# A change to a kernel

A Trainium2 kernel in raw Bass. Each change is traced through the code before it is run; then its result is given, and at the end why.

## The inputs

From the reference program:

~~~python
kernel_name = 'mk_gnn_resnorm_d2_gnn_r64_92fd05'
~~~

The reference program's inputs, by name, type and shape:

~~~text
x: float32 [100000, 64]
src: int32 [50000]
dst: int32 [50000]
edge_weight: float32 [50000]
L0_gnn_W1: float32 [64, 64]
L0_gnn_W2: float32 [64, 64]
L0_gnn_b1: float32 [1, 64]
L0_gnn_b2: float32 [1, 64]
L1_gnn_W1p: float32 [64, 64]
L1_gnn_b1p: float32 [64]
L1_gnn_W2p: float32 [64, 64]
L1_gnn_b2p: float32 [64]
L1_gnn_W1u: float32 [128, 64]
L1_gnn_b1u: float32 [64]
L1_gnn_W2u: float32 [64, 64]
L1_gnn_b2u: float32 [64]
~~~

## The kernel

This version passes the check below. Parts that the changes do not touch are left out, as marked.

~~~python
import numpy as np
import concourse.bass as bass
from concourse import mybir
from contextlib import ExitStack
F32 = mybir.dt.float32
I32 = mybir.dt.int32
ALU = mybir.AluOpType
ACT = mybir.ActivationFunctionType
AX_X = mybir.AxisListType.X
P = 128
D = 64
WT = 4
G = 8
R = WT + G
CR = P * G
GH = G // 2
M8 = D + 1
PAD = 640
ZR = 32
JOIN = 4
L2_EPS = 1e-12
LN_EPS = 1e-5
SLOPE = 0.2
RSQRT_SEED = 0x5F3759DF
def wait(eng, sem, n):
    if n > 0:
        eng.wait_ge(sem, n)
def lies(count, i, ring):
    return len(range(i, count, ring))
def gnn_kernel(nc, x, src, dst, edge_weight, w1a, w2a, b1a, b2a, w1p, b1p, w2p, b2p, w1u, b1u, w2u, b2u, out):
    N = x.shape[0]
    E = src.shape[0]
    EC = E // P
    ER = E - EC * P
    NWIN = -(-E // (WT * P))
    TILES = NWIN * WT
    assert EC < TILES
    NCH = -(-N // CR)
    TAIL = N - (NCH - 1) * CR
    TG = next(g for g in range(G, 0, -1) if TAIL % g == 0 and TAIL // g <= P)
    TP = TAIL // TG
    STEPS = max(NWIN, NCH)
    EARLY = 28 * WT
    BEFORE_SCATTER = 3
    SPAN = ((1, 2, 3, 4), tuple(b % JOIN + 1 for b in range(WT)))
    JW = sum(SPAN[1])
    table = nc.dram_tensor("table", (3 * N + PAD, D), F32, kind="Internal").ap()
    state = nc.dram_tensor("state", (2 * N + PAD, D), F32, kind="Internal").ap()
    joins = nc.dram_tensor("joins", (NWIN, JW, P, P), F32, kind="Internal").ap()
    table_rows = table[0:3 * N, :].rearrange("(n a) f -> n (a f)", a=3)
    state_rows = state[0:2 * N, :].rearrange("(n a) f -> n a f", a=2)
    def chunk(rows, c):
        at = c * CR
        p, g = (TP, TG) if c == NCH - 1 else (P, G)
        return rows[at:at + p * g], p, g
    def clearing():
        at = 0
        while at < N:
            left = min(N - at, P * ZR)
            p = next(p for p in range(P, 0, -1) if left % p == 0 and left // p <= ZR)
            yield at, p, left // p
            at += left
    ctx = ExitStack()
    with ctx:
        def sb(name, shape, dt=F32, c=ctx):
            return c.enter_context(nc.sbuf_tensor(name, shape, dt))
        def pb(name, c, banks=1):
            return c.enter_context(nc.psum_tensor(name, [P, 512] if banks == 1 else [P, banks, 512], F32))
        def sem(name, c=ctx):
            return c.enter_context(nc.semaphore(name))
        node = [sb("node_src", [P, TILES], I32), sb("node_dst", [P, TILES], I32)]
        ew = sb("ew", [P, TILES])
        key = [sb(f"key{n}", [P, TILES]) for n in range(2)]
        sidx = [sb(f"sidx{n}", [P, TILES], I32) for n in range(2)]
        ident = sb("ident", [P, P])
        wz = sb("wz", [P, P])
# ... lines 77 to 99 left out
        def first_edges():
            c = ExitStack()
            with c:
                XR, TR, MR = 4, 4, 3
                xg = sb("xg", [P, TILES, D], F32, c)
                xin = [sb(f"xin{s}", [P, G, D], F32, c) for s in range(XR)]
                rows2 = [sb(f"rows2_{s}", [P, G, 2, D], F32, c) for s in range(TR)]
# ... lines 107 to 109 left out
                trash = [sb(f"trash{n}", [P, WT], F32, c) for n in range(2)]
                shift = [sb(f"shift{n}", [P, TILES], F32, c) for n in range(2)]
                before = [sb(f"before{n}", [P, TILES], F32, c) for n in range(2)]
                earlier = sb("earlier", [P, WT * P], F32, c)
                weigh = [[sb(f"weigh{n}_{s}", [P, sum(SPAN[n]) * P], F32, c) for s in range(2)] for n in range(2)]
# ... lines 115 to 117 left out
                sums = [pb(f"sums0_{s}", c) for s in range(2)]
                prepared, masks, loaded, loaded2, keyed, padded, shifted = (sem(q) for q in (
                    "prepared", "masks", "loaded", "loaded2", "keyed", "padded", "shifted"))
                weights_in, zeroed, zeroed3 = sem("weights_in"), sem("zeroed"), sem("zeroed3")
                x_in = [sem(f"x_in{s}") for s in range(XR)]
                built = [sem(f"built{s}") for s in range(TR)]
                meaned, centred, copied = sem("meaned"), sem("centred"), sem("copied_x")
                joined = [sem(f"joined{s}") for s in range(2)]
                rows_up, weighed, counted = sem("rows_up0"), sem("weighed0"), sem("counted0")
                gated, indexed, indexed1 = sem("gated0"), sem("indexed0"), sem("indexed1")
                COARSE = EARLY // WT // 4 * 4
                RING = 12
                def arrival(k):
                    if k < COARSE:
                        return k // 4, 16 * WT * 4
                    pair = (k - COARSE) // 2
                    of = min(2, NWIN - COARSE - 2 * pair)
                    return COARSE // 4 + pair % RING, 16 * WT * (2 * (pair // RING) + of)
                gathered = [sem(f"gathered0_{q}") for q in range(COARSE // 4 + RING)]
                summed, taken, scattered = sem("summed0"), sem("taken0"), sem("scattered0")
                assert NWIN >= NCH
                order = [(0, 0)]
                done = 0
                for k in range(1, NWIN):
                    order.append((0, k))
                    while done < NWIN and (done <= k - 2 if k < BEFORE_SCATTER + 2 else done * NWIN <= k * (NWIN + 1)):
                        order.append((1, done))
                        done += 1
                order += [(1, w) for w in range(done, NWIN)]
                turn = {nk: q for q, nk in enumerate(order)}
                def block_of(n, k, b):
                    at = sum(SPAN[n][0:b])
                    return weigh[n][k % 2][:, at * P:(at + SPAN[n][b]) * P]
                with nc.Block() as block:
                    @block.sync
                    def _(sp):
                        def load_x(c):
                            of, p, g = chunk(x, c)
                            wait(sp, centred, c - XR + 1)
                            wait(sp, copied, c - XR + 1)
                            sp.dma_start(xin[c % XR][0:p, 0:g, :], of.rearrange("(g p) f -> p g f", g=g)).then_inc(x_in[c % XR], 16)
                        def store_rows(c):
                            to, p, g = chunk(table_rows[:, D:3 * D], c)
                            sp.wait_ge(centred, c + 1)
                            sp.wait_ge(copied, c + 1)
                            sp.dma_start(to.rearrange("(g p) f -> p g f", g=g),
                                         rows2[c % TR][0:p, 0:g, :, :].rearrange("p g a f -> p g (a f)")).then_inc(built[c % TR], 16)
                        def clear(rows, at, p, g, done):
                            sp.dma_start(rows[at:at + p * g, :].rearrange("(p g) f -> p g f", g=g), zeros[0:p, 0:g, :]).then_inc(done, 16)
                        sp.wait_ge(prepared, 1)
                        sp.dma_start(node[0][:, 0:EC], src[0:EC * P].rearrange("(p t) -> p t", p=P)).then_inc(loaded, 16)
                        if ER:
                            sp.dma_start(node[0][0:ER, EC:EC + 1], src[EC * P:E].rearrange("(p t) -> p t", t=1)).then_inc(loaded, 16)
                        for t, s in ((node[1], dst), (ew, edge_weight)):
                            sp.dma_start(t[:, 0:EC], s[0:EC * P].rearrange("(p t) -> p t", p=P)).then_inc(loaded2, 16)
                            if ER:
                                sp.dma_start(t[0:ER, EC:EC + 1], s[EC * P:E].rearrange("(p t) -> p t", t=1)).then_inc(loaded2, 16)
                        sp.wait_ge(prepared, 2)
                        pad = zeros[:, 0:PAD // P, :].rearrange("p r f -> p (r f)")
                        sp.dma_start(table[3 * N:3 * N + PAD, :].rearrange("(p r) f -> p (r f)", p=P), pad).then_inc(zeroed3, 16)
                        for c0 in range(XR):
                            load_x(c0)
                        for piece in clearing():
                            clear(table_rows[:, 0:D], *piece, zeroed3)
                        sp.dma_start(state[2 * N:2 * N + PAD, :].rearrange("(p r) f -> p (r f)", p=P), pad).then_inc(zeroed, 16)
                        sp.wait_ge(prepared, 3)
                        for to, of in weight_loads:
                            sp.dma_start(to, of).then_inc(weights_in, 16)
                        later = list(clearing())
                        for c0 in range(NCH):
                            store_rows(c0)
                            if c0 + XR < NCH:
                                load_x(c0 + XR)
                            if c0 % 3 == 2 and c0 // 3 < len(later):
                                clear(state_rows[:, 1, :], *later[c0 // 3], zeroed)
                        for piece in later[(NCH - 3) // 3 + 1:]:
                            clear(state_rows[:, 1, :], *piece, zeroed)
                        for s in range(TR):
                            sp.wait_ge(built[s], 16 * lies(NCH, s, TR))
                        sp.wait_ge(zeroed, 16 * (1 + len(later)))
                        sp.wait_ge(weights_in, 16 * len(weight_loads))
                    @block.gpsimd
                    def _(pool):
                        def gather(i):
                            pool.indirect_dma_start(out=xg[:, i, :], out_offset=None, in_=x[:, :],
                                                    in_offset=bass.IndirectOffsetOnAxis(ap=node[0][:, i:i + 1], axis=0),
                                                    ).then_inc(gathered[arrival(i // WT)[0]], 16)
                        def upto(k):
                            return min(EARLY + (TILES - EARLY) * k // (NWIN - 4), TILES)
                        def scatter(k):
                            pool.wait_ge(taken, k + 1)
                            pool.wait_ge(indexed, k + 1)
                            wait(pool, scattered, 16 * WT * k)
                            for b in range(WT):
                                i = k * WT + b
                                pool.indirect_dma_start(out=table[:, :], out_offset=bass.IndirectOffsetOnAxis(ap=sidx[0][:, i:i + 1], axis=0),
                                                        in_=ms[k % MR][:, b, :], in_offset=None, compute_op=ALU.add,
                                                        ).then_inc(scattered, 16)
                        pool.memset(ident[:, :], 0.0).then_inc(masks, 1)
                        pool.memset(earlier[:, :], 1.0).then_inc(masks, 1)
                        pool.wait_ge(masks, 2)
                        pool.affine_select(out=ident[:, :], in_=ident[:, :], compare_op=ALU.not_equal, fill=1.0, base=0,
                                           pattern=[[-1, P]], channel_multiplier=1).then_inc(masks, 1)
                        pool.affine_select(out=earlier[:, (WT - 1) * P:WT * P], in_=earlier[:, (WT - 1) * P:WT * P],
                                           compare_op=ALU.is_gt, fill=0.0, base=0, pattern=[[-1, P]], channel_multiplier=1
                                           ).then_inc(masks, 1)
                        pool.iota(trash_i[:, :], pattern=[[P, WT]], base=0, channel_multiplier=1).then_inc(masks, 1)
                        pool.wait_ge(loaded, 16 * (1 + (ER > 0)))
                        for i in range(EARLY):
                            gather(i)
                        pool.wait_ge(zeroed3, 16 * (1 + len(list(clearing()))))
                        for k in range(NWIN):
                            scatter(k)
                            for i in range(upto(k), upto(k + 1)):
                                gather(i)
                        pool.wait_ge(scattered, 16 * TILES)
                    @block.tensor
                    def _(pe):
                        def spread_rows(n, k):
                            q = turn[n, k]
                            if k >= 2:
                                pe.wait_ge(counted, turn[n, k - 2] + 1)
                            for b in range(WT):
                                i = k * WT + b
                                last = pe.transpose(rowp[n][k % 2][:, b * P:(b + 1) * P], key[n][:, i:i + 1].to_broadcast([P, P]),
                                                    ident[:, :])
                            last.then_inc(rows_up, 1)
                        def join(k):
                            pe.wait_ge(weighed, turn[0, k] + 1)
                            q, landed = arrival(k)
                            pe.wait_ge(gathered[q], landed)
                            wait(pe, taken, k - 1)
                            for a in range(WT):
                                for b in range(a, WT):
                                    last = pe.matmul(sums[k % 2][:, a * D:(a + 1) * D], block_of(0, k, b)[:, a * P:(a + 1) * P],
                                                     xg[:, k * WT + b, :], start=b == a, stop=b == WT - 1)
                            last.then_inc(summed, 1)
                        pe.wait_ge(masks, 5)
                        pe.wait_ge(padded, 2)
                        for n, k in order:
                            spread_rows(n, k)
                            if n == 0 and k >= 1:
                                join(k - 1)
                        join(NWIN - 1)
                    @block.scalar
                    def _(act):
                        def copy_x(c0):
                            act.wait_ge(x_in[c0 % XR], 16 * (c0 // XR + 1))
                            wait(act, built[c0 % TR], 16 * (c0 // TR))
                            act.activation(rows2[c0 % TR][:, :, 0, :], xin[c0 % XR][:, :, :], ACT.Copy).then_inc(copied, 1)
                        def take(k):
                            act.wait_ge(summed, k + 1)
                            wait(act, scattered, 16 * WT * (k - MR + 1))
                            act.activation(ms[k % MR][:, :, :].rearrange("p a f -> p (a f)"), sums[k % 2][:, 0:WT * D],
                                           ACT.Copy).then_inc(taken, 1)
                        def store_join(w):
                            act.wait_ge(weighed, turn[1, w] + 1)
                            act.dma_start(joins[w].rearrange("b p f -> p b f"), weigh[1][w % 2][:, :].rearrange("p (b f) -> p b f", f=P)
                                          ).then_inc(joined[w % 2], 16)
                        for n, k in order:
# ... lines 278 to 280 left out
                            if k >= 1:
                                take(k - 1)
                            if k < NCH:
                                copy_x(k)
                        take(NWIN - 1)
# ... lines 286 to 288 left out
                    def _(dve):
                        def build(c0):
                            s = c0 % TR
                            dve.wait_ge(x_in[c0 % XR], 16 * (c0 // XR + 1))
                            wait(dve, centred, c0 - 1)
                            dve.tensor_reduce(means[c0 % 2][:, :], xin[c0 % XR][:, :, :], AX_X, ALU.add).then_inc(meaned, 1)
                            wait(dve, built[s], 16 * (c0 // TR))
                            dve.wait_ge(meaned, c0 + 1)
                            dve.scalar_tensor_tensor(
                                out=rows2[s][:, :, 1, :], in0=means[c0 % 2][:, :].rearrange("p (g o) -> p g o", o=1).to_broadcast([P, G, D]),
                                scalar=-1.0 / D, in1=xin[c0 % XR][:, :, :], op0=ALU.mult, op1=ALU.add).then_inc(centred, 1)
                        def equal_rows(n, k):
                            q = turn[n, k]
                            dve.wait_ge(rows_up, q + 1)
                            if n == 0:
                                wait(dve, summed, k - 1)
                            else:
                                wait(dve, joined[k % 2], 16 * (k // 2))
                            for b in range(WT):
                                i, m = k * WT + b, SPAN[n][b]
                                last = dve.tensor_scalar(block_of(n, k, b), rowp[n][k % 2][:, (b + 1 - m) * P:(b + 1) * P],
                                                         key[n][:, i:i + 1], ew[:, i:i + 1], ALU.is_equal, ALU.mult)
                            last.then_inc(weighed, 1)
                            wait(dve, counted, q)
# ... lines 313 to 319 left out
                        def scatter_rows(k):
                            at = slice(k * WT, (k + 1) * WT)
                            dve.wait_ge(counted, turn[0, k] + 1)
                            dve.scalar_tensor_tensor(out=shift[0][:, at], in0=before[0][:, at], scalar=0.0, in1=shift[0][:, at],
                                                     op0=ALU.is_equal, op1=ALU.mult).then_inc(gated, 1)
                            dve.wait_ge(gated, k + 1)
                            dve.tensor_tensor(sidx[0][:, at], shift[0][:, at], trash[0][:, :], ALU.add).then_inc(indexed, 1)
                        def per_tile(t):
                            return t[:, :].rearrange("p (k b) -> p k b", b=WT)
                        for t in node:
                            dve.memset(t[:, EC:TILES], 0)
                        dve.memset(ew[:, EC:TILES], 0.0).then_inc(prepared, 1)
                        dve.memset(zeros[:, :, :], 0.0).then_inc(prepared, 1)
                        for t in (wp1, wp2, wu2, wz):
# ... lines 334 to 336 left out
                        dve.memset(key[0][:, EC:TILES], 3.0 * N)
                        dve.memset(key[1][:, EC:TILES], 2.0 * N + 1).then_inc(keyed, 1)
                        dve.wait_ge(masks, 5)
                        dve.tensor_scalar(trash[0][:, :], trash_i[:, :], 3.0 * N + 1, None, ALU.add)
                        dve.tensor_scalar(trash[1][:, :], trash_i[:, :], 2.0 * N + 2, None, ALU.add).then_inc(keyed, 1)
                        dve.wait_ge(prepared, 3)
                        for h in range(2):
# ... lines 344 to 347 left out
                            dve.memset(cenz[r, D:M8], D ** -0.5)
                        dve.wait_ge(loaded, 16 * (1 + (ER > 0)))
                        dve.wait_ge(loaded2, 32 * (1 + (ER > 0)))
                        dve.wait_ge(keyed, 2)
# ... lines 352 to 371 left out
                        dve.scalar_tensor_tensor(out=shift[1][:, :], in0=before[1][:, :], scalar=0.0, in1=shift[1][:, :],
                                                 op0=ALU.is_equal, op1=ALU.mult).then_inc(indexed1, 1)
                        dve.wait_ge(indexed1, 1)
                        dve.tensor_tensor(per_tile(sidx[1]), per_tile(shift[1]),
                                          trash[1][:, :].rearrange("p (o b) -> p o b", o=1).to_broadcast([P, NWIN, WT]),
                                          ALU.add).then_inc(indexed1, 1)
        def second_edges():
            c = ExitStack()
            with c:
                SB, SY, SW, SM = 6, 4, 3, 3
# ... lines 382 to 404 left out
                HALVES = WT // JOIN
# ... lines 406 to 412 left out
                ROUNDS = NWIN + 6
                def wide(t):
                    return t.rearrange("p (g o) -> p g o", o=1).to_broadcast([P, R, D])
                def banks(t, width):
                    return t[:, :, 0:R // 2 * M8].rearrange("p b (g f) -> p b g f", g=R // 2)[:, :, :, 0:width]
                def halves(t):
                    return t.rearrange("p (b g) f -> p b g f", b=2)
                with nc.Block() as block:
                    @block.sync
                    def _(sp):
                        def load(i):
                            s = i % SB
                            wait(sp, added, i - SB + 1)
                            rows, p, g = chunk(table_rows, i)
                            sp.dma_start(box[s][0:p, WT:WT + g, :, :].rearrange("p g a f -> p g (a f)"),
                                         rows.rearrange("(g p) f -> p g f", g=g)).then_inc(loaded[s], 16)
                        def load_join(i):
                            wait(sp, summed, i - SW + 1)
                            sp.dma_start(weigh[i % SW][:, :].rearrange("p (b f) -> p b f", f=P), joins[i].rearrange("b p f -> p b f")).then_inc(joined[i % SW], 16)
                        def store(i):
                            sp.wait_ge(normed, i + 1)
                            rows, p, g = chunk(state_rows[:, 0, :], i)
                            sp.dma_start(rows.rearrange("(g p) f -> p g f", g=g), y[i % SY][0:p, WT:WT + g, :]
                                         ).then_inc(stored[i % SY], 16)
                        for i in range(NWIN + 7):
# ... lines 438 to 446 left out
                    def _(pool):
                        def gather(i, h):
                            if h == 0:
                                wait(pool, added, i - SB + 1)
                            for b in range(JOIN * h, JOIN * (h + 1)):
                                at = i * WT + b
                                pool.indirect_dma_start(out=box[i % SB][:, b, :, :].rearrange("p a f -> p (a f)"), out_offset=None,
                                                        in_=table_rows[:, :],
                                                        in_offset=bass.IndirectOffsetOnAxis(ap=node[1][:, at:at + 1], axis=0),
                                                        ).then_inc(gathered[i % SB], 16)
                        def scatter(k, h):
                            if h == 0:
                                pool.wait_ge(taken, k + 1)
                                wait(pool, scattered[HALVES - 1], 16 * JOIN * k)
                            else:
                                pool.wait_ge(scattered[h - 1], 16 * JOIN * (k + 1))
                            for b in range(JOIN * h, JOIN * (h + 1)):
                                at = k * WT + b
                                pool.indirect_dma_start(out=state[:, :], out_offset=bass.IndirectOffsetOnAxis(ap=sidx[1][:, at:at + 1], axis=0),
                                                        in_=ms[k % SM][:, b, :], in_offset=None, compute_op=ALU.add,
                                                        ).then_inc(scattered[h], 16)
                        for i in range(SB):
                            for h in range(HALVES):
                                gather(i, h)
                        for k in range(NWIN):
                            for h in range(HALVES):
                                scatter(k, h)
                                if k + SB < NWIN:
                                    gather(k + SB, h)
                        for h in range(HALVES):
                            pool.wait_ge(scattered[h], 16 * JOIN * NWIN)
                    @block.tensor
                    def _(pe):
                        def turn(i, q):
                            n = 3 * i + q
                            wait(pe, turned_in, n - 1)
                            if q == 0:
                                pe.wait_ge(multiplied, i + 1)
                            for g in range(4):
                                last = pe.transpose(turned_p[n % 2][:, g * P:(g + 1) * P],
                                                    box[i % SB][:, 4 * q + g, 0:2, :].rearrange("p a f -> p (a f)"), ident[:, :])
                            last.then_inc(turned, 1)
                        def products(i, q):
                            n = 3 * i + q
                            pe.wait_ge(turned_in, n + 1)
                            wait(pe, leaked, n - 1)
                            pe.matmul(z_p[n % 2][:, :], wz[:, :], turned_s[q][:, :], start=True, stop=True).then_inc(z_up, 1)
                        def outputs(i, b):
                            if b == 0:
                                pe.wait_ge(leaked, 3 * i + 3)
                                wait(pe, scaled, i)
                                wait(pe, squared, i)
                            for g in range(R // 2):
                                r = b * (R // 2) + g
                                last = pe.matmul(o_p[:, b, g * M8:(g + 1) * M8], leaky[i % 2][r // 4][:, r % 4 * P:(r % 4 + 1) * P],
                                                 cenz[:, :], start=True, stop=True)
                            last.then_inc(o_up, 1)
                        def turn_neighbours(i):
                            pe.wait_ge(normed, i + 1)
                            wait(pe, nt_in, i)
                            for q in range(2):
                                last = pe.transpose(ffn[:, q * P:(q + 1) * P], y[i % SY][:, 2 * q:2 * q + 2, :].rearrange("p a f -> p (a f)"),
                                                    ident[:, :])
                            last.then_inc(nt_up, 1)
                        def first_product(i):
                            pe.wait_ge(nt_in, i + 1)
                            wait(pe, gelu1, i)
                            pe.matmul(ffn[:, 2 * P:4 * P], wp1[:, :], nt_s[:, :], start=True, stop=True).then_inc(mixed, 1)
                        def second_product(i):
                            pe.wait_ge(gelu1, i + 1)
                            wait(pe, gelu2, i)
                            pe.matmul(ffo[:, 0:WT * D], ones[:, :], bp2[:, :], start=True, stop=False)
                            for q in range(2):
                                last = pe.matmul(ffo[:, q * P:(q + 1) * P], g1[:, q * P:(q + 1) * P], wp2[:, :],
                                                 start=False, stop=q == 1)
                            last.then_inc(mixed2, 1)
                        def join(i):
                            pe.wait_ge(joined[i % SW], 16 * (i // SW + 1))
                            pe.wait_ge(gelu2, i + 1)
                            wait(pe, taken, i)
                            for a in range(WT):
                                until = a // JOIN * JOIN + JOIN
                                for b in range(a, until):
                                    at = sum(SPAN[1][0:b]) + a % JOIN
                                    last = pe.matmul(ffo[:, (WT + a) * D:(WT + a + 1) * D], weigh[i % SW][:, at * P:(at + 1) * P],
                                                     g2[i % 2][:, b * D:(b + 1) * D], start=b == a, stop=b == until - 1)
                            last.then_inc(summed, 1)
                        def of(t, lag, what, *more):
                            if 0 <= t - lag < NWIN:
                                what(t - lag, *more)
# ... lines 537 to 539 left out
                            of(t, 5, join)
                            of(t, 2, outputs, 0)
                            of(t, 2, outputs, 1)
                            of(t, 1, turn, 0)
                            of(t, 4, turn_neighbours)
                            of(t, 1, turn, 1)
                            of(t, 4, first_product)
                            of(t, 1, products, 0)
                            of(t, 1, turn, 2)
                            of(t, 1, products, 1)
                    @block.scalar
                    def _(act):
                        def evict(i, q):
                            act.wait_ge(turned, 3 * i + q + 1)
                            wait(act, z_up, 3 * (i - 1) + q + 1)
                            act.activation(turned_s[q][:, :], turned_p[(3 * i + q) % 2][:, :], ACT.Copy).then_inc(turned_in, 1)
                        def slope(i, q):
                            act.wait_ge(z_up, 3 * i + q + 1)
                            wait(act, o_up, 2 * (i - 1))
                            act.activation(leaky[i % 2][q][:, :], z_p[(3 * i + q) % 2][:, :], ACT.Identity, bias=bz2[:, 0:1], scale=SLOPE
                                           ).then_inc(sloped, 1)
                        def square(i):
                            act.wait_ge(o_up, 2 * (i + 1))
                            wait(act, summed_o, i)
                            act.activation(halves(sq_o[:, :, :]), banks(o_p, M8), ACT.Square).then_inc(squared, 1)
                        def square_centred(i):
                            act.wait_ge(added, i + 1)
                            wait(act, summed_y, i)
                            act.activation(sq_y[:, :, :], y[i % SY][:, :, :], ACT.Square, scale=D ** -0.5).then_inc(squared_y, 1)
                        def neighbours_in(i):
                            act.wait_ge(nt_up, i + 1)
                            wait(act, mixed, i)
                            act.activation(nt_s[:, :], ffn[:, 0:2 * P], ACT.Copy).then_inc(nt_in, 1)
                        def first_gelu(i):
                            act.wait_ge(mixed, i + 1)
                            wait(act, mixed2, i)
                            act.activation(g1[:, :], ffn[:, 2 * P:4 * P], ACT.Gelu, bias=bp1[:, 0:1]).then_inc(gelu1, 1)
                        def second_gelu(i):
                            act.wait_ge(mixed2, i + 1)
                            wait(act, summed, i - 1)
                            act.activation(g2[i % 2][:, :], ffo[:, 0:WT * D], ACT.Gelu).then_inc(gelu2, 1)
                        def take(i):
                            act.wait_ge(summed, i + 1)
                            for h in range(HALVES):
                                wait(act, scattered[h], 16 * JOIN * (i - SM + 1))
                            act.activation(ms[i % SM][:, :, :].rearrange("p a f -> p (a f)"), ffo[:, WT * D:2 * WT * D],
                                           ACT.Copy).then_inc(taken, 1)
                        def of(t, lag, what, *more):
                            if 0 <= t - lag < NWIN:
                                what(t - lag, *more)
# ... lines 590 to 597 left out
                            of(t, 4, neighbours_in)
                            of(t, 1, evict, 0)
                            of(t, 1, evict, 1)
                            of(t, 4, first_gelu)
                            of(t, 1, slope, 0)
                            of(t, 1, evict, 2)
                            of(t, 4, second_gelu)
                    @block.vector
                    def _(dve):
                        links = 0
                        def link(ins):
                            nonlocal links
                            links += 1
                            ins.then_inc(chain, 1)
                            dve.wait_ge(chain, links)
                        def multiply(i):
                            s = i % SB
                            dve.wait_ge(gathered[s], 16 * WT * (i // SB + 1))
                            dve.wait_ge(loaded[s], 16 * (i // SB + 1))
                            dve.tensor_tensor(box[s][:, :, 1, :], box[s][:, :, 1, :], box[s][:, :, 0, :], ALU.mult).then_inc(multiplied, 1)
                        def leak(i, q):
                            n = 3 * i + q
                            dve.wait_ge(sloped, n + 1)
                            dve.scalar_tensor_tensor(out=leaky[i % 2][q][:, :], in0=z_p[n % 2][:, :], scalar=bz[:, 0:1],
                                                     in1=leaky[i % 2][q][:, :], op0=ALU.add, op1=ALU.max).then_inc(leaked, 1)
                        def sum_centred(i):
                            dve.wait_ge(squared_y, i + 1)
                            dve.tensor_reduce(v2[(i + 1) % 2][:, 1, :], sq_y[:, :, :], AX_X, ALU.add).then_inc(summed_y, 1)
                        def sum_outputs(i):
                            dve.wait_ge(squared, i + 1)
                            dve.tensor_reduce(v2[i % 2][:, 0, :], sq_o[:, :, :], AX_X, ALU.add).then_inc(summed_o, 1)
                        def roots(t):
                            at = slice(0 if t - 2 < NWIN else 1, 2 if t >= 3 else 1)
                            v, r = v2[t % 2], root[t % 2]
                            if t >= 3:
                                dve.wait_ge(summed_y, t - 2)
                                dve.tensor_scalar(v[:, 1, :], v[:, 1, :], LN_EPS, None, ALU.add).then_inc(guarded, 1)
                            if t - 2 < NWIN:
                                dve.wait_ge(summed_o, t - 1)
                                dve.tensor_scalar(v[:, 0, :], v[:, 0, :], L2_EPS, None, ALU.max).then_inc(guarded, 1)
                            dve.wait_ge(guarded, min(t - 1, NWIN) + max(t - 2, 0))
                            v, r = v[:, at, :], r[:, at, :]
                            a, b, e, u = (m[:, at, :] for m in mid)
                            link(dve.tensor_scalar(r.bitcast(I32), v.bitcast(I32), -0.5, float(RSQRT_SEED), ALU.mult, ALU.add))
                            for _ in range(3):
                                link(dve.scalar_tensor_tensor(out=a, in0=r, scalar=-0.5, in1=v, op0=ALU.mult, op1=ALU.mult))
                                link(dve.tensor_tensor(b, a, r, ALU.mult))
                                link(dve.scalar_tensor_tensor(out=r, in0=b, scalar=1.5, in1=r, op0=ALU.add, op1=ALU.mult))
                        def scale(i):
                            s = i % SY
                            wait(dve, stored[s], 16 * (i // SY))
                            wait(dve, nt_up, i - SY + 1)
                            dve.tensor_tensor(halves(y[s][:, :, :]), banks(o_p, D), halves(wide(root[i % 2][:, 0, :])), ALU.mult
                                              ).then_inc(scaled, 1)
                        def add_rows(i):
                            s = i % SY
                            dve.wait_ge(scaled, i + 1)
                            dve.tensor_tensor(y[s][:, :, :], y[s][:, :, :], box[i % SB][:, :, 2, :], ALU.add).then_inc(added, 1)
                        def normalize(i):
                            s = i % SY
                            dve.tensor_tensor(y[s][:, :, :], y[s][:, :, :], wide(root[(i + 1) % 2][:, 1, :]), ALU.mult).then_inc(normed, 1)
                        def of(t, lag, what, *more):
                            if 0 <= t - lag < NWIN:
                                what(t - lag, *more)
                        for t in range(ROUNDS):
                            of(t, 3, sum_centred)
                            of(t, 2, sum_outputs)
                            if 2 <= t < NWIN + 3:
                                roots(t)
                            of(t, 1, leak, 0)
                            of(t, 1, leak, 1)
                            of(t, 2, scale)
                            of(t, 1, leak, 2)
                            of(t, 3, normalize)
                            of(t, 2, add_rows)
                            of(t, 0, multiply)
        def last_rows():
            c = ExitStack()
            with c:
                SP_, SY, SV = 8, 8, 4
                pair = [sb(f"pair{s}", [P, G, 2, D], F32, c) for s in range(SP_)]
                y = [sb(f"y2_{s}", [P, G, D], F32, c) for s in range(SY)]
                small = {q: [sb(f"{q}2_{s}", [P, G], F32, c) for s in range(SV)] for q in ("ssq", "inv", "var", "rstd")}
                mhalf = sb("mhalf", [P, G], F32, c)
                sq_o = [sb(f"sq_o2_{s}", [P, G, M8], F32, c) for s in range(2)]
                sq_y = [sb(f"sq_y2_{s}", [P, G, D], F32, c) for s in range(2)]
                turned_s = [[sb(f"turned_s2_{s}_{h}", [P, GH * P], F32, c) for h in range(2)] for s in range(2)]
                hid_s = [sb(f"hid_s{s}", [P, GH * P], F32, c) for s in range(2)]
                out_s = [sb(f"out_s{s}", [P, GH * P], F32, c) for s in range(2)]
                turned_p = [pb(f"turned_p2_{h}", c) for h in range(2)]
                hid_p = pb("hid_p", c)
                out_p = pb("out_p", c)
                cen_p = [pb(f"cen_p{s}", c, 2) for s in range(2)]
                loaded = [sem(f"loaded2_{s}") for s in range(SP_)]
                stored = [sem(f"stored2_{s}") for s in range(SY)]
                two = lambda name: [sem(f"{name}_{h}") for h in range(2)]
                turned, turned_in, hid_up = two("turned2"), two("turned_in2"), two("hid_up2")
                (half_in, preset, hid_in, out_up, out_in, cen_up, squared, summed_o, guarded_o, inv_in, scaled, added, squared_y,
                 summed_y, guarded_y, rstd_in, normed) = (sem(f"{q}2") for q in (
                     "half_in", "preset", "hid_in", "out_up", "out_in", "cen_up", "squared", "summed_o", "guarded_o", "inv_in", "scaled",
                     "added", "squared_y", "summed_y", "guarded_y", "rstd_in", "normed"))
                def wide(t):
                    return t[:, :].rearrange("p (g o) -> p g o", o=1).to_broadcast([P, G, D])
                def banks(t, width):
                    return t[:, :, 0:GH * M8].rearrange("p b (g f) -> p b g f", g=GH)[:, :, :, 0:width]
                def halves(t):
                    return t.rearrange("p (b g) f -> p b g f", b=2)
                def of(t, lag, what, *more):
                    if 0 <= t - lag < NCH:
                        what(t - lag, *more)
                with nc.Block() as block:
                    @block.sync
                    def _(sp):
                        def load(i):
                            s = i % SP_
                            wait(sp, added, i - SP_ + 1)
                            rows, p, g = chunk(state_rows, i)
                            sp.dma_start(pair[s][0:p, 0:g, :, :].rearrange("p g a f -> p g (a f)"),
                                         rows.rearrange("(p g) a f -> p g (a f)", g=g)).then_inc(loaded[s], 16)
                        def store(i):
                            sp.wait_ge(normed, i + 1)
                            rows, p, g = chunk(out, i)
                            sp.dma_start(rows.rearrange("(p g) f -> p g f", g=g), y[i % SY][0:p, 0:g, :]).then_inc(stored[i % SY], 16)
                        for t in range(NCH + 10):
                            of(t, 0, load)
                            of(t, 10, store)
                        for s in range(SY):
                            sp.wait_ge(stored[s], 16 * lies(NCH, s, SY))
                    @block.gpsimd
                    def _(pool):
                        def inverse_norm(i):
                            pool.wait_ge(guarded_o, i + 1)
                            wait(pool, scaled, i - SV + 1)
                            pool.tensor_tensor(small["inv"][i % SV][:, :], small["ssq"][i % SV][:, :], mhalf[:, :], ALU.pow
                                               ).then_inc(inv_in, 1)
                        def inverse_deviation(i):
                            pool.wait_ge(guarded_y, i + 1)
                            wait(pool, normed, i - SV + 1)
                            pool.tensor_tensor(small["rstd"][i % SV][:, :], small["var"][i % SV][:, :], mhalf[:, :], ALU.pow
                                               ).then_inc(rstd_in, 1)
# ... lines 738 to 743 left out
                    def _(pe):
                        def turn(i, h):
                            pe.wait_ge(loaded[i % SP_], 16 * (i // SP_ + 1))
                            wait(pe, turned_in[h], i)
                            for g in range(GH):
                                last = pe.transpose(turned_p[h][:, g * P:(g + 1) * P],
                                                    pair[i % SP_][:, 2 * g + h, :, :].rearrange("p a f -> p (a f)"), ident[:, :])
                            last.then_inc(turned[h], 1)
                        def hidden(i):
                            wait(pe, hid_in, i)
                            for h in range(2):
                                pe.wait_ge(turned_in[h], i + 1)
                                pe.matmul(hid_p[h * D:(h + 1) * D, :], wu1[:, :], turned_s[i % 2][h][:, :], start=True, stop=True
                                          ).then_inc(hid_up[h], 1)
                        def output(i):
                            pe.wait_ge(hid_in, i + 1)
                            wait(pe, out_in, i)
                            pe.matmul(out_p[:, :], wu2[:, :], hid_s[i % 2][:, :], start=True, stop=True).then_inc(out_up, 1)
                        def centre(i):
                            pe.wait_ge(out_in, i + 1)
                            wait(pe, scaled, i - 1)
                            wait(pe, squared, i - 1)
                            for g in range(GH):
                                at = g % 2 * 2 * M8
                                last = pe.matmul(cen_p[i % 2][:, g // 2, at:at + 2 * M8], out_s[i % 2][:, g * P:(g + 1) * P], cen[:, :],
                                                 start=True, stop=True)
                            last.then_inc(cen_up, 1)
# ... lines 771 to 777 left out
                    def _(act):
                        def gelu_hidden(i):
                            for h in range(2):
                                act.wait_ge(hid_up[h], i + 1)
                            wait(act, out_up, i - 1)
                            act.activation(hid_s[i % 2][:, :], hid_p[:, :], ACT.Gelu, bias=bu1[:, 0:1]).then_inc(hid_in, 1)
                        def gelu_out(i):
                            act.wait_ge(out_up, i + 1)
                            wait(act, cen_up, i - 1)
                            act.activation(out_s[i % 2][:, :], out_p[:, :], ACT.Gelu, bias=bu2[:, 0:1]).then_inc(out_in, 1)
                        def square(i):
                            act.wait_ge(cen_up, i + 1)
                            wait(act, summed_o, i - 1)
                            act.activation(halves(sq_o[i % 2][:, :, :]), banks(cen_p[i % 2], M8), ACT.Square).then_inc(squared, 1)
                        def square_centred(i):
                            act.wait_ge(added, i + 1)
                            wait(act, summed_y, i - 1)
                            act.activation(sq_y[i % 2][:, :, :], y[i % SY][:, :, :], ACT.Square, scale=D ** -0.5).then_inc(squared_y, 1)
                        def evict(i, h):
                            act.wait_ge(turned[h], i + 1)
                            wait(act, hid_up[h], i - 1)
                            act.activation(turned_s[i % 2][h][:, :], turned_p[h][:, :], ACT.Copy).then_inc(turned_in[h], 1)
                        act.activation(hid_s[0][:, 0:1], ident[:, 0:1], ACT.Gelu).then_inc(preset, 1)
                        act.wait_ge(preset, 1)
# ... lines 802 to 809 left out
                    def _(dve):
                        def sum_outputs(i):
                            dve.wait_ge(squared, i + 1)
                            wait(dve, inv_in, i - SV + 1)
                            dve.tensor_reduce(small["ssq"][i % SV][:, :], sq_o[i % 2][:, :, :], AX_X, ALU.add).then_inc(summed_o, 1)
                        def guard_outputs(i):
                            ssq = small["ssq"][i % SV]
                            dve.wait_ge(summed_o, i + 1)
                            dve.tensor_scalar(ssq[:, :], ssq[:, :], L2_EPS, None, ALU.max).then_inc(guarded_o, 1)
                        def scale(i):
                            s = i % SY
                            dve.wait_ge(inv_in, i + 1)
                            dve.wait_ge(cen_up, i + 1)
                            wait(dve, stored[s], 16 * (i // SY))
                            dve.tensor_tensor(halves(y[s][:, :, :]), banks(cen_p[i % 2], D), halves(wide(small["inv"][i % SV])),
                                              ALU.mult).then_inc(scaled, 1)
                        def add_rows(i):
                            s = i % SY
                            dve.wait_ge(scaled, i + 1)
                            dve.wait_ge(loaded[i % SP_], 16 * (i // SP_ + 1))
                            dve.wait_ge(turned[1], i + 1)
                            dve.tensor_tensor(y[s][:, :, :], y[s][:, :, :], pair[i % SP_][:, :, 0, :], ALU.add).then_inc(added, 1)
                        def sum_centred(i):
                            dve.wait_ge(squared_y, i + 1)
                            wait(dve, rstd_in, i - SV + 1)
                            dve.tensor_reduce(small["var"][i % SV][:, :], sq_y[i % 2][:, :, :], AX_X, ALU.add).then_inc(summed_y, 1)
                        def guard_variance(i):
                            var = small["var"][i % SV]
                            dve.wait_ge(summed_y, i + 1)
                            dve.tensor_scalar(var[:, :], var[:, :], LN_EPS, None, ALU.add).then_inc(guarded_y, 1)
                        def normalize(i):
                            s = i % SY
                            dve.wait_ge(rstd_in, i + 1)
                            dve.wait_ge(squared_y, i + 1)
                            dve.tensor_tensor(y[s][:, :, :], y[s][:, :, :], wide(small["rstd"][i % SV]), ALU.mult).then_inc(normed, 1)
                        for t in range(NCH + 8):
                            of(t, 6, sum_centred)
# ... lines 847 to 855 left out
_INS = ['x', 'src', 'dst', 'edge_weight', 'L0_gnn_W1', 'L0_gnn_W2', 'L0_gnn_b1', 'L0_gnn_b2', 'L1_gnn_W1p', 'L1_gnn_b1p',
        'L1_gnn_W2p', 'L1_gnn_b2p', 'L1_gnn_W1u', 'L1_gnn_b1u', 'L1_gnn_W2u', 'L1_gnn_b2u']
def kernel(**inputs):
# ... lines 859 to 864 left out
    for name in _INS:
        a = _np.ascontiguousarray(inputs[name])
        arrays[f"in_{name}"] = a
        args.append(nc.dram_tensor(f"in_{name}", a.shape, _mybir.dt.from_np(a.dtype), kind="ExternalInput").ap())
    args.append(nc.dram_tensor("out_0", arrays["in_x"].shape, _mybir.dt.float32, kind="ExternalOutput").ap())
# ... lines 870 to 873 left out
~~~

## The check

Each version is built for the chip and then run in the instruction-level simulator with its race detector on. The run must end, and the outputs must be finite and agree with the reference within bounds. A version can fail by a data race, a semaphore race, a deadlock, NaN or inf, wrong values, a read of memory that it has not written, or a refusal by the build. The simulator fills memory that was never written with NaN and refuses most reads of bytes that still belong to an earlier tile. The race detector takes semaphore waits and drains, with what follows from them, as order. Queue order serves between TensorE's matmuls and transposes, except in the row-tile case below; on another engine it does not order a compute instruction's write after an earlier compute instruction's read, whatever the distance. It also counts as data races, when nothing orders them, two engines on one PSUM bank and 32-partition quadrant, reads included; two matmuls from different row tiles of one tiling mode into one bank and quadrant; and two Pool instructions in which different Q7 cores both read or both write the same 16 partitions, the cores being counted from each operand's start partition. A wait on an engine's compute instruction covers its earlier compute instructions. Most reads of SBUF or PSUM bytes last written under another tensor's name are refused, padding included.

## Change 1, to the kernel above

~~~diff
--- before.py
+++ after.py
@@ -480,8 +480,10 @@
                         def turn(i, q):
                             n = 3 * i + q
                             wait(pe, turned_in, n - 1)
+                            wait(pe, multiplied, n - 1)
                             if q == 0:
-                                pe.wait_ge(multiplied, i + 1)
+                                pe.wait_ge(gathered[i % SB], 16 * WT * (i // SB + 1))
+                                pe.wait_ge(loaded[i % SB], 16 * (i // SB + 1))
                             for g in range(4):
                                 last = pe.transpose(turned_p[n % 2][:, g * P:(g + 1) * P],
                                                     box[i % SB][:, 4 * q + g, 0:2, :].rearrange("p a f -> p (a f)"), ident[:, :])
@@ -489,6 +491,7 @@
                         def products(i, q):
                             n = 3 * i + q
                             pe.wait_ge(turned_in, n + 1)
+                            pe.wait_ge(multiplied, n + 1)
                             wait(pe, leaked, n - 1)
                             pe.matmul(z_p[n % 2][:, :], wz[:, :], turned_s[q][:, :], start=True, stop=True).then_inc(z_up, 1)
                         def outputs(i, b):
@@ -552,7 +555,7 @@
                         def evict(i, q):
                             act.wait_ge(turned, 3 * i + q + 1)
                             wait(act, z_up, 3 * (i - 1) + q + 1)
-                            act.activation(turned_s[q][:, :], turned_p[(3 * i + q) % 2][:, :], ACT.Copy).then_inc(turned_in, 1)
+                            act.activation(turned_s[q][0:D, :], turned_p[(3 * i + q) % 2][0:D, :], ACT.Copy).then_inc(turned_in, 1)
                         def slope(i, q):
                             act.wait_ge(z_up, 3 * i + q + 1)
                             wait(act, o_up, 2 * (i - 1))
@@ -610,11 +613,11 @@
                             links += 1
                             ins.then_inc(chain, 1)
                             dve.wait_ge(chain, links)
-                        def multiply(i):
-                            s = i % SB
-                            dve.wait_ge(gathered[s], 16 * WT * (i // SB + 1))
-                            dve.wait_ge(loaded[s], 16 * (i // SB + 1))
-                            dve.tensor_tensor(box[s][:, :, 1, :], box[s][:, :, 1, :], box[s][:, :, 0, :], ALU.mult).then_inc(multiplied, 1)
+                        def multiply(i, q):
+                            n = 3 * i + q
+                            dve.wait_ge(turned_in, n + 1)
+                            wait(dve, z_up, n - 2)
+                            dve.tensor_tensor(turned_s[q][D:P, :], turned_p[n % 2][D:P, :], turned_s[q][0:D, :], ALU.mult).then_inc(multiplied, 1)
                         def leak(i, q):
                             n = 3 * i + q
                             dve.wait_ge(sloped, n + 1)
@@ -670,7 +673,8 @@
                             of(t, 1, leak, 2)
                             of(t, 3, normalize)
                             of(t, 2, add_rows)
-                            of(t, 0, multiply)
+                            for q in range(3):
+                                of(t, 1, multiply, q)
         def last_rows():
             c = ExitStack()
             with c:
~~~

### Trace

1. The hunks in order, all in `second_edges`.
   - PE `turn`: adds `wait(pe, multiplied, n - 1)`. For q == 0 it replaces the wait on `multiplied` at i + 1 with waits on `gathered[i % SB]` and `loaded[i % SB]`.
   - PE `products`: adds `pe.wait_ge(multiplied, n + 1)`.
   - ACT `evict`: now copies partitions 0:64 only, from `turned_p[n % 2]` to `turned_s[q]`.
   - DVE `multiply`: becomes `multiply(i, q)`, with n = 3i + q. It waits `turned_in` at n + 1 and `z_up` at n - 2, then writes `turned_s[q][64:128]` from PSUM `turned_p[n % 2][64:128]` times `turned_s[q][0:64]`. `multiplied` now counts three per window.
   - DVE round loop: `of(t, 0, multiply)` becomes `of(t, 1, multiply, q)` for q = 0, 1, 2, still at the end of the round.

2. Does the transposed product have the same value? The transpose takes `box[...][:, 4 * q + g, 0:2, :]` viewed as `p (a f)`, so a = 0 lands on partitions 0..63 and a = 1 on 64..127. Formerly a = 1 already held a1 * a0. Now partitions 64..127 hold raw a1, and multiplying them by partitions 0..63 of the same columns gives a1 * a0 for the same feature and node. All 512 columns of the four transposes are covered by `[D:P, :]`. The value is the same, and the later reader of `box`, `add_rows`, takes a = 2 only, which neither version alters.

3. Are the operands legal for VectorE? The output is SBUF from partition 64, in0 is PSUM from partition 64 and in1 is SBUF from partition 0. The Trainium skill's PSUM page allows VectorE at most one PSUM tensor input, and there is exactly one here. The hang rule for two SBUF inputs in different quadrants does not apply, since only one input is in SBUF. ACT's 64-partition copy starts at partition 0 on both sides. No refusal follows from these lines.

4. Who writes `turned_s[q]` before `products` reads all 128 partitions? Partitions 0:64 come from `evict`, counted by `turned_in` to n + 1. Partitions 64:128 come from `multiply`, counted by `multiplied` to n + 1. For n = 0 both counts are 1. The new wait closes that read; what it depends on must be followed next.

5. Run DVE by hand. Round t = 0: `of(0, 3)`, `of(0, 2)` and `of(0, 1)` all fall outside 0 <= t - lag, `roots` starts at t = 2, and `multiply` now has lag 1, so nothing is issued. Formerly `multiply(0)` ran here. Round t = 1: `sum_centred` and `sum_outputs` are out of range, and `roots` is skipped. The first issued is `leak(0, 0)`, with `dve.wait_ge(sloped, n + 1)`, which is `sloped` >= 1. After it come `leak(0, 1)`, `leak(0, 2)` and only then `multiply(0, 0)`.

6. Who brings `sloped` to 1? `slope(0, 0)` on ACT ends in `.then_inc(sloped, 1)`, and it begins with `act.wait_ge(z_up, 3 * i + q + 1)`, which is `z_up` >= 1. ACT first passes `evict(0, 0)` and `evict(0, 1)`, whose `turned` counts 1 and 2 come from `turn(0, 0)` and `turn(0, 1)`. Those two transposes have no positive count on `turned_in` or `multiplied`, because n - 1 is -1 and 0. They need only the gathers and the load of slot 0, which need nothing from DVE for i = 0. So ACT reaches `slope(0, 0)` and stands at `z_up` >= 1.

7. Who brings `z_up` to 1? It is `pe.matmul(z_p[n % 2]...)` in `products(0, 0)`. Before the matmul stand `turned_in` >= 1, which is met by `evict(0, 0)`, and the new `pe.wait_ge(multiplied, n + 1)`, which is `multiplied` >= 1. The only printed increment of `multiplied` in this block is the `then_inc(multiplied, 1)` of `multiply(i, q)`. The first of those, `multiply(0, 0)`, is behind `leak(0, 0)` in the DVE stream. DVE cannot pass `sloped` >= 1.

8. Could the DVE wait be overtaken? A wait holds its own engine's stream, and the Trainium skill's engine pages state VectorE's queue is strict FIFO. `multiply(0, 0)` therefore cannot start ahead of `leak(0, 0)`. The cycle is: DVE `leak(0, 0)` waits on ACT `slope(0, 0)`, which waits on PE `products(0, 0)`, which waits on DVE `multiply(0, 0)`, which is behind `leak(0, 0)`. No count or timing breaks it, and the later trips are the same: for a middle window i, `leak(i, 0)` needs 3i + 1 on `sloped` while `multiply(i, 0)` follows it in round i + 1.

9. Is the unprinted part of the PE, ACT or DVE setup able to change this? Lines 537 to 539 and 590 to 597 hold the round loops' heads and some calls and are left out. The printed calls fix the order of `turn`, `products`, `evict` and `slope` well enough, and the DVE loop is printed in full. Setup lines 406 to 412 are left out as well; the names of the semaphores are used unchanged.

10. The remaining places, briefly. Reuse of `turned_p[n % 2]`: `turn` n + 2 waits `turned_in` and `multiplied` at n + 1, so both readers of bank n % 2 have ended. Reuse of `turned_s[q]`: the earlier readers are `multiply` n - 3, which `products` n - 3 waits for, and `products` n - 3, counted by `z_up` n - 2, which is what `multiply` and `evict` wait for. ACT and DVE on one `turned_p` bank: `multiply` starts after `turned_in` n + 1, and partitions 0:64 and 64:128 are different quadrants in any case. These close with no race.

11. Does the first block still finish, so that the stall is met? Nothing in `first_edges` is altered, so the program enters `second_edges`, where DVE, ACT and PE stop in round 1. SP's `load(6)` then waits on `added`, which never rises, and its stores would need `normed`, which never rises either.

12. Weighing: values, operands and buffer reuse hold up, but the three-engine cycle at window 0 is certain on every schedule and is met before any output is stored. The forecast is a deadlock, with DVE standing at `dve.wait_ge(sloped, n + 1)` in `leak(0, 0)`.

Verdict before the run: it deadlocks (chance of passing: 2 in 100).

### Result

The version deadlocked.

~~~text
DeadlockException: Deadlock detected!
simulate(): machine quiescent with 26 timeline(s) still parked — deadlock:
  core 0 I-10257: parked on SemWait { wait: SyncWait { sync_type: semaphore, id: 194, ant_name: Some("taken1"), wait_mode: sem_ge_imm, wait_value: Some(1), wait_reg: None }, receive_overhead_ns: 8 }
  core 0 I-12837: parked on SemWait { wait: SyncWait { sync_type: semaphore, id: 171, ant_name: Some("multiplied1"), wait_mode: sem_ge_imm, wait_value: Some(1), wait_reg: None }, receive_overhead_ns: 29 }
  core 0 I-19878: parked on SemWait { wait: SyncWait { sync_type: semaphore, id: 174, ant_name: Some("z_up1"), wait_mode: sem_ge_imm, wait_value: Some(1), wait_reg: None }, receive_overhead_ns: 8 }
  core 0 I-23386: parked on SemWait { wait: SyncWait { sync_type: semaphore, id: 175, ant_name: Some("sloped1"), wait_mode: sem_ge_imm, wait_value: Some(1), wait_reg: None }, receive_overhead_ns: 7 }
[cut]
~~~

## Trying a fix

Steps 5 to 8 found it: `z_up1`, `multiplied1` and `sloped1`, each parked at 1, are the cycle through `slope(0, 0)`, `products(0, 0)` and `leak(0, 0)`; `taken1` starves behind it. The fault is the multiply loop's place after the leaks, so it moves before `leak(i, 0)`.

~~~diff
--- before.py
+++ after.py
@@ -668,4 +668,6 @@
                             if 2 <= t < NWIN + 3:
                                 roots(t)
+                            for q in range(3):
+                                of(t, 1, multiply, q)
                             of(t, 1, leak, 0)
                             of(t, 1, leak, 1)
@@ -674,6 +676,4 @@
                             of(t, 3, normalize)
                             of(t, 2, add_rows)
-                            for q in range(3):
-                                of(t, 1, multiply, q)
         def last_rows():
             c = ExitStack()
~~~

The three multiplies of window i need its transposes and evictions, `products(i, 0)`, `slope(i, 0)` and leaks of window i - 1, but no leak of window i. Every wait then points backwards. Buffer reuse stays counted by `z_up`, `turned_in` and `multiplied`. The risks are the left-out calls, likely `products(i, 2)` and later slopes in the next round, and an operand fault the stall hid. A pass is likely. Chance of passing: 88 in 100.

The patched version passed the check.

The run confirms that placing the three multiplies ahead of `leak(i, 0)` removes the cycle, and it found no second fault; the patched version was not run on a chip. The patch cures the fault and keeps the change whole. It orders more than the cycle asks: `leak(i, 0)` now also stands behind `evict(i, 2)`, through `multiply(i, 2)`, which it does not need. By the printed waits only `multiply(i, 0)` has to come before `leak(i, 0)`.

## Why change 1 failed

The deciding rule comes from the code: a wait stops every later instruction of its engine's stream, so a producer must not stand behind a wait that its own result feeds. The skill's VectorE strict FIFO queue agrees. Before the change, `multiply(i)` was issued in round i, one round ahead of `leak(i, 0)`, and waited on gathers and load only. A chip would hang on the same cycle (not run).

The trace in hindsight. The forecast of a deadlock was right, and steps 5 to 8 decided it. The result settles step 11's question of whether the program reaches `second_edges`: the parked semaphores are that block's. Step 9 left the PE and ACT loop heads unseen; the parked waits agree with the order taken from the printed calls. The first version was built, so nothing in step 3 was refused there, but its run stopped at window 0 before any multiply, so it did not test steps 2 and 10 or execute step 3's VectorE operands. The patched version ran to the end with those lines unchanged, and its pass agrees with their arguments on value, operands, buffer reuse and banks.

To carry over. When a producing step moves later in its engine's stream, or another engine gains a wait on it, walk the producing engine's first rounds in issue order and check that no earlier wait there depends, through the other engines, on that step.
